# A change to a kernel

A Trainium2 kernel in Tile for eight cores. Each change is traced through the code before it is run; then its result is given, and at the end why.

## The inputs

From the reference program:

~~~python
kernel_name = 'mk_xattn_ffn_d1_seqx_r4_8832a4'
~~~

The reference program's inputs, by name, type and shape, before any split over the cores:

~~~text
x: bfloat16 [16, 128, 256]
ctx_1024: bfloat16 [16, 128, 256]
L0_xattn_w_q: bfloat16 [256, 256]
L0_xattn_b_q: bfloat16 [256]
L0_xattn_w_k: bfloat16 [256, 256]
L0_xattn_b_k: bfloat16 [256]
L0_xattn_w_v: bfloat16 [256, 256]
L0_xattn_b_v: bfloat16 [256]
L0_xattn_w_o: bfloat16 [256, 256]
L0_xattn_b_o: bfloat16 [256]
L0_ffn_W_fc: bfloat16 [1024, 256]
L0_ffn_W_proj: bfloat16 [256, 1024]
~~~

## The kernel

This version passes the check below.

~~~python
from contextlib import ExitStack
import concourse.tile as tile
from concourse import bass, mybir
from concourse.libnrt import (
    PhysicalAddress,
    get_dma_mask_from_physical,
    logical_to_physical_core_id,
)
CORES = 8
EPS = 1e-5
ALL = ("core_a", "core_b", "hbm")
def input_shard_spec():
    return {
        "x": (ALL, None, None), "ctx_1024": (ALL, None, None),
        "L0_ffn_W_fc": (ALL, None), "L0_ffn_W_proj": (None, ALL),
    }
def lif_thresholds(beta=0.9, steps=5):
    def count(y):
        mem, n = 0.0, 0
        for _ in range(steps):
            mem = beta * mem + y - (1.0 if mem > 1.0 else 0.0)
            n += mem > 1.0
        return n
    out = []
    for k in range(1, steps + 1):
        lo, hi = 0.0, 4.0
        for _ in range(80):
            mid = 0.5 * (lo + hi)
            lo, hi = (lo, mid) if count(mid) >= k else (mid, hi)
        out.append(lo)
    return out
def kernel(tc: tile.TileContext, ins: dict, outs: list) -> None:
    nc = tc.nc
    bf, f16, f32, i32 = mybir.dt.bfloat16, mybir.dt.float16, mybir.dt.float32, mybir.dt.int32
    Alu, Act = mybir.AluOpType, mybir.ActivationFunctionType
    P, D, H, F, NB = 128, 256, 16, 1024, 2
    S5 = 5.0
    out = outs[0]
    with (
        tc.sbuf_pool(name="const", bufs=1) as cp,
        tc.sbuf_pool(name="work", bufs=2) as wp,
        tc.psum_pool(name="psum", bufs=1) as ps,
    ):
        ring, taken = list(range(8)), [0]
        def bank(shape, dt=f32, at=None):
            if at is None:
                at = ring.pop(0)
                ring.append(at)
            taken[0] += 1
            return ps.tile(shape, dt, name=f"s{taken[0]}", offset=2048 * at)
        def vcopy(dst, src):
            nc.vector.tensor_copy(dst, src)
        def acopy(dst, src):
            nc.scalar.copy(dst, src)
        def mm(dst, lhsT, rhs, start=True, stop=True, **kw):
            nc.tensor.matmul(dst, lhsT=lhsT, rhs=rhs, start=start, stop=stop, **kw)
        with tc.manual_schedule(), ExitStack() as ctx_stack:
            def load(name, ap, shape):
                t = cp.tile(shape, bf, name=name)
                nc.sync.dma_start(out=t[:], in_=ap)
                return t
            def wload(n):
                return load(n, ins["L0_xattn_" + n][:, :].rearrange("(c p) d -> p c d", p=P), [P, 2, D])
            x = load("x_sb", ins["x"][:, :, :].rearrange("b s d -> s b d"), [P, NB, D])
            ctx = load("ctx_sb", ins["ctx_1024"][:, :, :].rearrange("b s d -> s b d"), [P, NB, D])
            wk, wq = wload("w_k"), wload("w_q")
            wfc = load("wfc", ins["L0_ffn_W_fc"][:, :], [P, 1, D])
            wpr = load("wpr", ins["L0_ffn_W_proj"][:, :].rearrange("(c p) f -> p c f", p=P), [P, 2, P])
            wv, wo = wload("w_v"), wload("w_o")
            bqk = cp.tile([P, D], bf, name="bqk")
            bv = cp.tile([P, D], bf, name="bv")
            bo = cp.tile([P, D], bf, name="bo")
            def bload(eng, t, i, n):
                eng.dma_start(out=t[i:i + 1, :], in_=ins["L0_xattn_" + n][:].unsqueeze(0))
            junk = cp.tile([P, D], bf, name="junk")
            nc.vector.memset(junk[:], 0.5)
            for t in (bqk, bv):
                nc.vector.memset(t[:].bitcast(mybir.dt.uint32), 0)
            ident = cp.tile([P, P], bf, name="ident")
            nc.gpsimd.memset(ident[:], 1.0)
            nc.gpsimd.affine_select(
                out=ident[:], in_=ident[:], pattern=[[1, P]], compare_op=Alu.is_equal,
                fill=0.0, base=0, channel_multiplier=-1,
            )
            pidx = cp.tile([P, 1], i32, name="pidx")
            nc.gpsimd.iota(pidx[:], pattern=[[0, 1]], base=0, channel_multiplier=1)
            bload(nc.gpsimd, bqk, 0, "b_k")
            bload(nc.gpsimd, bqk, 1, "b_q")
            bload(nc.gpsimd, bv, 0, "b_v")
            nc.gpsimd.dma_start(out=bo[:], in_=ins["L0_xattn_b_o"][:].unsqueeze(0).to_broadcast([P, D]))
            def warm(n, cols=D):
                wt = bank([P, D])
                for _ in range(n):
                    mm(wt[:, :cols], junk[:, :P], junk[:, :cols])
            warm(11)
            mhalf = cp.tile([P, 1], f32, name="mhalf")
            nc.vector.memset(mhalf[:], -0.5)
            V = cp.tile([P, NB, H + 2, 17], bf, name="V")
            nc.vector.memset(V[:, :, :, 16:17], 1.0)
            nc.vector.memset(V[:, :, H:, :], 1.0)
            pbit = cp.tile([P, 1], i32, name="pbit")
            nc.vector.tensor_scalar(pbit[:], pidx[:], 16, None, Alu.bitwise_and)
            mask = cp.tile([P, 2], f32, name="mask")
            nc.vector.tensor_scalar(mask[:, 1:2], pbit[:], 0.25 / 16, None, Alu.mult)
            nc.vector.tensor_scalar(mask[:, 0:1], mask[:, 1:2], -1.0, 0.25, Alu.mult, Alu.add)
            cen = cp.tile([P, 2, D], bf, name="cen")
            nc.vector.memset(cen[:], -1.0 / D)
            for c in range(2):
                nc.vector.tensor_scalar(cen[:, c, c * P:(c + 1) * P], ident[:], -1.0 / D, None, Alu.add)
            ident5 = cp.tile([P, P], bf, name="ident5")
            nc.vector.tensor_scalar(ident5[:], ident[:], S5, None, Alu.mult)
            wmine = cp.tile([P, 4, P], bf, name="wmine")
            wall = cp.tile([P, CORES, 4 * P], bf, name="wall")
            every = [cp.tile([P, CORES - 1, D], bf, name=f"every{b}") for b in range(NB)]
            cc = ctx_stack.enter_context(tc.collective(
                replica_groups=[list(range(CORES))], shared_outs=[t[:] for t in (wall, *every)], sems=1 + NB))
            stats = cp.tile([P, NB, 6], f32, name="stats")
            mv = cp.tile([P, NB, 2], f32, name="mv")
            rstd = cp.tile([P, NB], f32, name="rstd")
            xn = cp.tile([P, NB, D], bf, name="xn")
            xc = cp.tile([P, NB, D], bf, name="xc")
            for b in range(NB):
                nc.vector.bn_stats(stats[:, b, :], x[:, b, :])
                nc.vector.bn_aggr(mv[:, b, :], stats[:, b, :])
                nc.vector.tensor_scalar(rstd[:, b:b + 1], mv[:, b, 1:2], EPS, None, Alu.add)
                nc.gpsimd.tensor_tensor(rstd[:, b:b + 1], rstd[:, b:b + 1], mhalf[:], Alu.pow)
            def norm_apply(b):
                nc.vector.tensor_scalar(
                    xn[:, b, :], x[:, b, :], mv[:, b, 0:1], rstd[:, b:b + 1], Alu.subtract, Alu.mult
                )
            def transposed(dst, src, rs, cs, copy, at=None):
                pt = bank([P, len(cs), len(rs), P], bf, at)
                for i, c in enumerate(cs):
                    for j, r in enumerate(rs):
                        nc.tensor.transpose(pt[:, i, j, :], src[:, r, c * P:(c + 1) * P], ident[:])
                to = dst[:, cs[0]:cs[-1] + 1, rs[0] * P:(rs[-1] + 1) * P]
                if copy is None:
                    return lambda eng: eng(to, pt[:].rearrange("p c r q -> p c (r q)"))
                copy(to, pt[:].rearrange("p c r q -> p c (r q)"))
            def sq(name):
                return cp.tile([P, 2, D], bf, name=name)
            ctxT, xnT, wkT, wqT, wvT, woC = (
                sq(n) for n in ("ctxT", "xnT", "wkT", "wqT", "wvT", "woC"))
            K = cp.tile([P, 2, D], bf, name="K")
            Q = cp.tile([P, 2, 2, D], bf, name="Q")
            kept = {}
            def keep(name, b, shape, dt=bf):
                if (name, b) not in kept:
                    kept[name, b] = cp.tile(shape, dt, name=f"{name}{b}")
                return kept[name, b]
            def bsl(b):
                return slice(b * P, (b + 1) * P)
            def proj(pt, wT, actT, bias, b, c):
                mm(pt, bqk[:, c * P:(c + 1) * P], pick(bias), True, False)
                for k in range(2):
                    mm(pt, wT[:, k, c * P:(c + 1) * P], actT[:, k, bsl(b)], False, k == 1)
            def kproj(b, copy):
                kt = bank([P, 2, P])
                for c in range(2):
                    proj(kt[:, c, :], wkT, ctxT, 0, b, c)
                copy(K[:, :, bsl(b)], kt[:])
            def qproj(b, c, eng):
                qt = bank([P, P])
                proj(qt[:], wqT, xnT, 1, b, c)
                if eng == "v":
                    nc.vector.tensor_tensor(
                        Q[:, c, :, bsl(b)], qt[:].unsqueeze(1).to_broadcast([P, 2, P]),
                        mask[:].unsqueeze(2).to_broadcast([P, 2, P]), Alu.mult)
                else:
                    for i in range(2):
                        nc.scalar.mul(Q[:, c, i, bsl(b)], qt[:], mask[:, i:i + 1])
            def qproj_both(b):
                qt = bank([P, 2, P])
                for c in range(2):
                    proj(qt[:, c, :], wqT, xnT, 1, b, c)
                nc.vector.tensor_tensor(
                    Q[:, :, :, bsl(b)], qt[:].unsqueeze(2).to_broadcast([P, 2, 2, P]),
                    mask[:].unsqueeze(1).unsqueeze(3).to_broadcast([P, 2, 2, P]), Alu.mult)
            E = {}
            def scores(b, j):
                sc = bank([P, 2, 2, P])
                for c in range(2):
                    mm(sc[:, c, :, :], K[32 * j:32 * j + 32, c, bsl(b)], Q[32 * j:32 * j + 32, c, :, bsl(b)],
                       tile_position=(32 * j, 0))
                e = cp.tile([P, 2, 2, P], bf, name=f"e{b}{j}")
                nc.scalar.activation(e[:], sc[:], Act.Exp)
                E[b, j] = e
            def values():
                vt = bank([P, NB, D])
                for b in range(NB):
                    mm(vt[:, b, :], pick(0), bv[:], True, False)
                    for k in range(2):
                        mm(vt[:, b, :], ctxT[:, k, bsl(b)], wvT[:, k, :], False, k == 1)
                def scaled(b):
                    nc.vector.tensor_scalar(
                        V[:, b, 0:H, 0:16], vt[:, b, :].rearrange("p (h e) -> p h e", e=16), S5, None, Alu.mult)
                return scaled
            def pick(i):
                return ident[:, i:i + 1].to_broadcast([P, P])
            thetas = lif_thresholds()
            heads = cp.tile([P, 2, 8], bf, name="heads")
            for i, scale in enumerate((1.0 / 64, 1.0)):
                nc.gpsimd.memset(heads[:, i, :], scale)
            for base, step, sign in ((0, 16, -1), (15, 16, 1)):
                nc.gpsimd.affine_select(
                    out=heads[:], in_=heads[:], pattern=[[0, 2], [sign * step, 8]], compare_op=Alu.is_ge,
                    fill=0.0, base=base, channel_multiplier=-sign,
                )
            ones = cp.tile([P, 1], bf, name="ones")
            nc.gpsimd.memset(ones[:], 1.0)
            mean_w = cp.tile([P, 1], bf, name="mean_w")
            nc.gpsimd.memset(mean_w[:], 1.0 / D)
            transposed(ctxT, ctx, (0, 1), (0, 1), acopy)
            transposed(wkT, wk, (0, 1), (0, 1), acopy)
            norm_apply(0)
            transposed(wqT, wq, (0, 1), (0, 1), vcopy)
            transposed(xnT, xn, (0,), (0, 1), vcopy)
            norm_apply(1)
            kproj(0, acopy)
            bsum = cp.tile([P, 1], f32, name="bsum")
            mean = cp.tile([P, NB], f32, name="mean")
            xb = cp.tile([P, NB, D], f32, name="xb")
            nc.vector.reduce_sum(bsum[:], bo[:], axis=mybir.AxisListType.X)
            def add_bias(b):
                nc.gpsimd.tensor_tensor(xb[:, b, :], x[:, b, :], bo[:], Alu.add)
            def center(b):
                nc.gpsimd.tensor_tensor(
                    xc[:, b, :], xb[:, b, :], mean[:, b:b + 1].to_broadcast([P, D]), Alu.subtract)
            sqk = cp.tile([P, 2, D], bf, name="sqk")
            nc.gpsimd.tensor_tensor(sqk[:, :, bsl(0)], K[:, :, bsl(0)], K[:, :, bsl(0)], Alu.mult)
            nc.gpsimd.tensor_scalar(bsum[:], bsum[:], 1.0 / D, None, Alu.mult)
            nc.gpsimd.tensor_tensor(mean[:], mv[:, :, 0], bsum[:].to_broadcast([P, NB]), Alu.add)
            qproj(0, 0, "v")
            qproj(0, 1, "a")
            transposed(xnT, xn, (1,), (0, 1), vcopy)
            kproj(1, acopy)
            wmt = bank([P, 4, P], bf)
            for k in range(2):
                nc.tensor.transpose(wmt[:, k, :], wfc[:, 0, k * P:(k + 1) * P], ident[:])
                nc.tensor.transpose(wmt[:, 2 + k, :], wpr[:, k, :], ident[:])
            vcopy(wmine[:], wmt[:])
            transposed(wvT, wv, (0, 1), (0, 1), vcopy)
            inc = cc.remote_dma_broadcast_einops(
                wall[:], wmine[:].rearrange("p k f -> p (k f)"), remote_sem=cc.sems[0], repeat="R p f -> S p R f")
            cc.wait_inc(cc.sems[0], inc, acquire=[wall[:]])
            nc.gpsimd.tensor_tensor(sqk[:, :, bsl(1)], K[:, :, bsl(1)], K[:, :, bsl(1)], Alu.mult)
            for b in range(NB):
                add_bias(b)
                center(b)
            NORM_LIMIT = 8.0
            sqq = cp.tile([P, NB, 2, 2, P], bf, name="sqq")
            nc.vector.tensor_tensor(sqq[:, 0], Q[:, :, :, bsl(0)], Q[:, :, :, bsl(0)], Alu.mult)
            for j in range(4):
                scores(0, j)
            qt = bank([P, 2, P])
            for c in range(2):
                proj(qt[:, c, :], wqT, xnT, 1, 1, c)
            nc.vector.tensor_tensor(
                Q[:, :, :, bsl(1)], qt[:].unsqueeze(2).to_broadcast([P, 2, 2, P]),
                mask[:].unsqueeze(1).unsqueeze(3).to_broadcast([P, 2, 2, P]), Alu.mult)
            scale_values = values()
            nc.vector.tensor_tensor(sqq[:, 1], Q[:, :, :, bsl(1)], Q[:, :, :, bsl(1)], Alu.mult)
            scale_values(0)
            def center_wo():
                wct = bank([P, 2, D])
                for k in range(2):
                    for r in range(2):
                        mm(wct[:, k, :], wo[:, r, k * P:(k + 1) * P], cen[:, r, :], r == 0, r == 1)
                return wct
            norms_ps = bank([P, 66])
            norms = norms_ps[:, :64].rearrange("p (a c b h) -> p a c b h", a=2, c=2, b=NB)
            def norms_k(b):
                for c in range(2):
                    mm(norms[:, 0, c, b, :], sqk[:, c, bsl(b)], heads[:, 0, :])
            def norms_q(b):
                for c in range(2):
                    for i in range(2):
                        mm(norms[:, 1, c, b, :], sqq[:, b, c, i, :], heads[:, 1, :], i == 0, i == 1)
            norms_k(0)
            norms_q(0)
            wct = center_wo()
            for k in range(2):
                for r in range(2):
                    mm(norms_ps[:, 64 + k:65 + k], wo[:, r, k * P:(k + 1) * P], mean_w[:], r == 0, r == 1)
            norms_k(1)
            norms_q(1)
            scores(1, 0)
            scores(1, 1)
            acopy(woC[:], wct[:])
            within = cp.tile([P, 64], bf, name="within")
            counts = cp.tile([P, 1], bf, name="counts")
            count = cp.tile([1, 1], i32, name="count")
            wom = cp.tile([P, 2], bf, name="wom")
            nc.vector.tensor_scalar(
                within[:], norms_ps[:, :64], NORM_LIMIT, 0.0, Alu.is_le, Alu.add,
                accum_out=counts[:])
            scale_values(1)
            vcopy(wom[:], norms_ps[:, 64:])
            def safe_scores(b):
                for j in range(4):
                    sc = bank([P, 2, 2, P])
                    for c in range(2):
                        for i in range(2):
                            mm(sc[:, c, i, :], Q[32 * j:32 * j + 32, c, i, bsl(b)], K[32 * j:32 * j + 32, c, bsl(b)],
                               tile_position=(32 * j, 0))
                    top = wp.tile([P, 2, 2], f32, name="top")
                    nc.vector.reduce_max(top[:], sc[:], axis=mybir.AxisListType.X)
                    less = wp.tile([P, 2, 2, P], f32, name="less")
                    nc.vector.tensor_tensor(
                        less[:], sc[:], top[:].unsqueeze(3).to_broadcast([P, 2, 2, P]), Alu.subtract)
                    eb = wp.tile([P, 2, 2, P], bf, name="eb")
                    nc.scalar.activation(eb[:], less[:], Act.Exp)
                    et = bank([P, 2, 2, P], bf)
                    for c in range(2):
                        for i in range(2):
                            nc.tensor.transpose(et[:, c, i, :], eb[:, c, i, :], ident[:])
                    vcopy(E[b, j][:], et[:])
            fin = cp.tile([P, NB, D], bf, name="fin")
            atts, attTs, xcps, x2cs, x2s = {}, {}, {}, {}, {}
            rs, h2s, yss, inds, means = {}, {}, {}, {}, {}
            def weigh(b, half):
                at = bank([P, 2, 4, 3, 17])
                for jj in range(2):
                    j = 2 * half + jj
                    for c in range(2):
                        for i in range(2):
                            h = 8 * c + 2 * j + i
                            mm(at[:, c, 2 * jj + i], E[b, j][:, c, i, :], V[:, b, h:h + 3, :])
                return at[:, :, :, 0, :]
            def divide(b, half, at, between=lambda: None):
                att = atts[b] = keep("att", b, [P, 2, 2, 4, 16])
                rec = wp.tile([P, 2, 4], f32, name="rec")
                nc.vector.reciprocal(rec[:], at[:, :, :, 16])
                between()
                nc.vector.tensor_tensor(
                    att[:, :, half], at[:, :, :, 0:16], rec[:].unsqueeze(3).to_broadcast([P, 2, 4, 16]), Alu.mult)
            def attend(b, half):
                divide(b, half, weigh(b, half))
            def attend_T(b, copy):
                atp = bank([P, 2, P], bf)
                attf = atts[b][:].rearrange("p c n h e -> p (c n h e)")
                for k in range(2):
                    nc.tensor.transpose(atp[:, k, :], attf[:, k * P:(k + 1) * P], ident[:])
                attT = keep("attT", b, [P, 2, P])
                copy(attT[:], atp[:])
                attTs[b] = attT
            def center2_start(b):
                xcps[b] = [bank([P, P]) for _ in range(2)]
                for c in range(2):
                    cs = slice(c * P, (c + 1) * P)
                    mm(xcps[b][c][:], xc[:, b, cs], ident5[:], True, False)
            def center2(b, copies):
                x2c = wp.tile([P, 2, P], bf, name="x2c")
                for c in range(2):
                    for k in range(2):
                        mm(xcps[b][c][:], woC[:, k, c * P:(c + 1) * P], attTs[b][:, k, :], False, k == 1)
                    copies[c](x2c[:, c, :], xcps[b][c][:])
                x2cs[b] = x2c
            def variance(b):
                sqr = wp.tile([P, 2, P], bf, name="sqr")
                nc.gpsimd.tensor_tensor(sqr[:], x2cs[b][:], x2cs[b][:], Alu.mult)
                vb = bank([P, 2])
                for k in range(2):
                    mm(vb[:, 1:2], attTs[b][:, k, :], wom[:, k:k + 1], k == 0, k == 1)
                for c in range(2):
                    mm(vb[:, 0:1], sqr[:, c, :], mean_w[:], c == 0, c == 1)
                inv = wp.tile([P, 1], f32, name="inv")
                nc.vector.tensor_scalar(inv[:], vb[:, 0:1], EPS * S5 * S5, None, Alu.add)
                nc.vector.reciprocal(inv[:], inv[:])
                means[b] = wp.tile([P, 1], f32, name="mean2")
                nc.vector.tensor_scalar(means[b][:], vb[:, 1:2], 0.2, mean[:, b:b + 1], Alu.mult, Alu.add)
                return inv
            def residual(b, parts):
                for n in range(parts):
                    x2s[b, n] = bank([P, D // parts], at=X2[b] if n == 0 else ring.pop(0))
                    for c in range(n * 2 // parts, (n + 1) * 2 // parts):
                        lo = c * P - n * D // parts
                        mm(x2s[b, n][:, lo:lo + P], x2cs[b][:, c, :], ident[:], lo == 0, False)
            hidden_units = ((0, 3), (3, 6), (6, 8))
            def hidden(b, n, eng):
                lo, hi = hidden_units[n]
                if n == 0:
                    rs[b] = wp.tile([P, 8, P], bf, name="r")
                    h2s[b] = wp.tile([P, 8, P], bf, name="h2")
                hp = bank([P, hi - lo, P])
                for f in range(lo, hi):
                    for k in range(2):
                        mm(hp[:, f - lo, :], wall[:, f, k * P:(k + 1) * P], x2cs[b][:, k, :], k == 0, k == 1)
                if eng == "v":
                    nc.vector.tensor_scalar(rs[b][:, lo:hi, :], hp[:], 0.0, None, Alu.max)
                else:
                    nc.scalar.activation(rs[b][:, lo:hi, :], hp[:], Act.Relu)
            def square(b, n):
                lo, hi = hidden_units[n]
                nc.vector.tensor_tensor(h2s[b][:, lo:hi, :], rs[b][:, lo:hi, :], rs[b][:, lo:hi, :], Alu.mult)
            def drive(b, n, parts):
                lo, hi = n * D // parts, (n + 1) * D // parts
                y = bank([P, hi - lo])
                for f in range(8):
                    mm(y[:], h2s[b][:, f, :], wall[:, f, 2 * P + lo:2 * P + hi], f == 0, f == 7)
                yss[b, n] = y, lo, hi
            def drive_out(b, n, inv, eng):
                ps_y, lo, hi = yss[b, n]
                yss[b, n] = y = wp.tile([P, hi - lo], f16, name=f"y{b}{n}")
                if eng == "v":
                    nc.vector.tensor_scalar(y[:], ps_y[:], inv[:], None, Alu.mult)
                else:
                    nc.scalar.activation(y[:], ps_y[:], Act.Copy, scale=inv[:])
                inds[b, n] = wp.tile([P, 5, hi - lo], bf, name=f"ind{b}{n}"), lo, hi
            def spikes(b, n):
                for k, th in enumerate(lif_thresholds()):
                    nc.vector.tensor_scalar(inds[b, n][0][:, k, :], yss[b, n][:], th, None, Alu.is_gt)
            def add_spikes(b, n):
                ind, lo, hi = inds[b, n]
                for k in range(5):
                    mm(x2s[b, n][:], ident[:], ind[:, k, :], False, k == 4)
            def finish(b, n):
                _, lo, hi = inds[b, n]
                nc.vector.scalar_tensor_tensor(
                    fin[:, b, lo:hi], x2s[b, n][:], 0.2, means[b][:].to_broadcast([P, hi - lo]), Alu.mult, Alu.add)
            first = weigh(0, 0)
            count_ps = bank([1, 1])
            mm(count_ps[:], counts[:], ones[:])
            divide(0, 0, first, lambda: vcopy(count[:], count_ps[:]))
            attend(0, 1)
            scores(1, 2)
            scores(1, 3)
            X2 = ring[1], ring[0]
            del ring[:2]
            engines = [mybir.EngineType.PE, mybir.EngineType.Activation, mybir.EngineType.DVE]
            n_within = nc.values_load(count[:], engines=engines)
            with tc.If(n_within != 64 * P, preferred_fallthrough_block=False):
                for b in range(NB):
                    safe_scores(b)
                attend(0, 0)
                attend(0, 1)
            attend_T(0, vcopy)
            center2_start(0)
            warm(3)
            center2(0, (vcopy, acopy))
            attend(1, 0)
            attend(1, 1)
            hidden(0, 0, "a")
            hidden(0, 1, "a")
            attend_T(1, vcopy)
            hidden(0, 2, "a")
            center2_start(1)
            square(0, 0)
            square(0, 1)
            center2(1, (acopy, acopy))
            square(0, 2)
            residual(0, 1)
            t0 = variance(0)
            drive(0, 0, 1)
            drive_out(0, 0, t0, "a")
            spikes(0, 0)
            hidden(1, 0, "a")
            hidden(1, 1, "a")
            hidden(1, 2, "a")
            for n in range(3):
                square(1, n)
            residual(1, 2)
            t1 = variance(1)
            add_spikes(0, 0)
            finish(0, 0)
            drive(1, 0, 2)
            drive_out(1, 0, t1, "a")
            spikes(1, 0)
            drive(1, 1, 2)
            drive_out(1, 1, t1, "a")
            spikes(1, 1)
            add_spikes(1, 0)
            add_spikes(1, 1)
            finish(1, 0)
            finish(1, 1)
            dst = out[:, :, :].rearrange("(r b) s d -> s b r d", b=NB)
            for arm in tc.SwitchCoreId([mybir.EngineType.Pool, mybir.EngineType.SP], n=128):
                rank = arm.logical % CORES
                node = arm.logical - rank
                to = PhysicalAddress.from_phys(logical_to_physical_core_id(node))
                if rank == 0:
                    cc.wait_entry_barrier(synchronizes=[e[:] for e in every])
                    total = 0
                    for r in range(1, CORES):
                        frm = logical_to_physical_core_id(node + r)
                        total += bin(get_dma_mask_from_physical(frm, to.phys)).count("1")
                for b in range(NB):
                    if rank:
                        cc.remote_dma(
                            every[b][:, rank - 1, :], fin[:, b, :], remote_sem=cc.sems[1 + b],
                            pid=to.pnc, routing_id=to.rid,
                            dma_engine_mask=get_dma_mask_from_physical(arm.pa.phys, to.phys),
                        )
                    else:
                        nc.sync.dma_start(out=dst[:, b, 0, :], in_=fin[:, b, :])
                        cc.wait_inc(cc.sems[1 + b], total, acquire=[every[b][:]])
                        nc.sync.dma_start(out=dst[:, b, 1:, :], in_=every[b][:])
~~~

## The check

Each version is built for the chip and then run in the instruction-level simulator with its race detector on. The run must end, and the outputs must be finite and agree with the reference within bounds. A version can fail by a data race, a semaphore race, a deadlock, NaN or inf, wrong values, a read of memory that it has not written, or a refusal by the build. The simulator fills memory that was never written with NaN and refuses most reads of bytes that still belong to an earlier tile. Tile gives a tile its slot at its first write; tiles of one tag take their slots in the order in which the code first writes them, while other ready work may be reordered; a deadlock over slots is found when the kernel is built.

## Change 1, to the kernel above

~~~diff
--- before.py
+++ after.py
@@ -248,18 +248,18 @@
                 add_bias(b)
                 center(b)
             NORM_LIMIT = 8.0
-            sqq = cp.tile([P, NB, 2, 2, P], bf, name="sqq")
-            nc.vector.tensor_tensor(sqq[:, 0], Q[:, :, :, bsl(0)], Q[:, :, :, bsl(0)], Alu.mult)
+            sqq0 = cp.tile([P, 2, 2, P], bf, name="sqq0")
+            sqq1 = cp.tile([P, 2, P], bf, name="sqq1")
+            nc.vector.tensor_tensor(sqq0[:], Q[:, :, :, bsl(0)], Q[:, :, :, bsl(0)], Alu.mult)
             for j in range(4):
                 scores(0, j)
             qt = bank([P, 2, P])
             for c in range(2):
                 proj(qt[:, c, :], wqT, xnT, 1, 1, c)
-            nc.vector.tensor_tensor(
-                Q[:, :, :, bsl(1)], qt[:].unsqueeze(2).to_broadcast([P, 2, 2, P]),
-                mask[:].unsqueeze(1).unsqueeze(3).to_broadcast([P, 2, 2, P]), Alu.mult)
+            q1 = cp.tile([P, 2, P], bf, name="q1")
+            nc.vector.tensor_copy(q1[:], qt[:])
+            nc.vector.scalar_tensor_tensor(sqq1[:], q1[:], 1.0 / 16, q1[:], Alu.mult, Alu.mult)
             scale_values = values()
-            nc.vector.tensor_tensor(sqq[:, 1], Q[:, :, :, bsl(1)], Q[:, :, :, bsl(1)], Alu.mult)
             scale_values(0)
             def center_wo():
                 wct = bank([P, 2, D])
@@ -272,20 +272,17 @@
             def norms_k(b):
                 for c in range(2):
                     mm(norms[:, 0, c, b, :], sqk[:, c, bsl(b)], heads[:, 0, :])
-            def norms_q(b):
-                for c in range(2):
-                    for i in range(2):
-                        mm(norms[:, 1, c, b, :], sqq[:, b, c, i, :], heads[:, 1, :], i == 0, i == 1)
             norms_k(0)
-            norms_q(0)
+            for c in range(2):
+                for i in range(2):
+                    mm(norms[:, 1, c, 0, :], sqq0[:, c, i, :], heads[:, 1, :], i == 0, i == 1)
+            norms_k(1)
+            for c in range(2):
+                mm(norms[:, 1, c, 1, :], sqq1[:, c, :], heads[:, 1, :])
             wct = center_wo()
             for k in range(2):
                 for r in range(2):
                     mm(norms_ps[:, 64 + k:65 + k], wo[:, r, k * P:(k + 1) * P], mean_w[:], r == 0, r == 1)
-            norms_k(1)
-            norms_q(1)
-            scores(1, 0)
-            scores(1, 1)
             acopy(woC[:], wct[:])
             within = cp.tile([P, 64], bf, name="within")
             counts = cp.tile([P, 1], bf, name="counts")
@@ -294,8 +291,8 @@
             nc.vector.tensor_scalar(
                 within[:], norms_ps[:, :64], NORM_LIMIT, 0.0, Alu.is_le, Alu.add,
                 accum_out=counts[:])
-            scale_values(1)
-            vcopy(wom[:], norms_ps[:, 64:])
+            for i in range(2):
+                nc.vector.tensor_scalar(Q[:, :, i, bsl(1)], q1[:], mask[:, i:i + 1], None, Alu.mult)
             def safe_scores(b):
                 for j in range(4):
                     sc = bank([P, 2, 2, P])
@@ -423,8 +420,10 @@
             mm(count_ps[:], counts[:], ones[:])
             divide(0, 0, first, lambda: vcopy(count[:], count_ps[:]))
             attend(0, 1)
-            scores(1, 2)
-            scores(1, 3)
+            for j in range(4):
+                scores(1, j)
+            scale_values(1)
+            vcopy(wom[:], norms_ps[:, 64:])
             X2 = ring[1], ring[0]
             del ring[:2]
             engines = [mybir.EngineType.PE, mybir.EngineType.Activation, mybir.EngineType.DVE]
~~~

### Trace

1. The diff, hunk by hunk.
   - Hunk 1: `sqq` becomes `sqq0` [P,2,2,P] and `sqq1` [P,2,P]. A new SBUF tile `q1` takes a copy of `qt`. The masked write of Q for batch 1 and its square leave this place.
   - Hunk 2: `norms_q` is opened out. Batch 1 uses one matmul per `c` from `sqq1`. `norms_k(1)` moves ahead of `center_wo()`. `scores(1, 0)` and `scores(1, 1)` go from here.
   - Hunk 3: `scale_values(1)` and `vcopy(wom[:], ...)` leave, and two `tensor_scalar` writes of `Q[:, :, i, bsl(1)]` come in.
   - Hunk 4: all four `scores(1, j)` come after `attend(0, 1)`. Then come `scale_values(1)` and the copy of `wom`. PSUM banks from the ring are touched through the changed order.

2. Is `sqq1` the right value? `mask` is 0.25 in one of its two columns and 0 in the other, per partition: `pbit` is 0 or 16, and column 1 is 16 * 0.25/16 = 0.25 or 0. The old sum over `i` of Q squared is therefore q²/16. The new line computes `q1 * (1.0 / 16) * q1`, which is the same up to bf16 rounding of `q1`. `heads[:, 1, :]` holds scale 1.0 in both forms. The norm only feeds the test `NORM_LIMIT`, so the rounding matters little.

3. Are the new operands legal? `tensor_copy` reads PSUM f32 `qt` and writes bf16 SBUF. `scalar_tensor_tensor` takes `q1` twice, both inputs from partition 0 in SBUF, so the quadrants agree, as the Trainium skill's VectorE page asks. `tensor_scalar` takes `mask[:, i:i + 1]`, an f32 [P,1] operand, with output and input shaped [P,2,P]. These hold.

4. Who writes Q for batch 1 before its first read? The loop `for i in range(2)` fills `Q[:, :, i, bsl(1)]` for i = 0 and 1, both `c` halves. The first reads are in `scores(1, 0)`, later in the code, and in `safe_scores(1)`, later still. `sqq0` reads only `bsl(0)`. No hole is left.

5. Do the norm groups harm each other through the written-bits? All are in the bank of `norms_ps`. Each start clears the bank's bits, as the Trainium skill's PSUM page states. Batch 0's pair (i = 0, then i = 1) runs with nothing between, batch 1's groups are single matmuls, and the `mean_w` pairs run r = 0, 1 adjacent. No open group is cut.

6. The ring now, counted from 0. `warm` 0, `ctxT` 1, `wkT` 2, `wqT` 3, `xnT` 4, `kproj(0)` 5, `qproj` 6 and 7, `xnT` 0, `kproj(1)` 1, `wmt` 2, `wvT` 3, `scores(0, 0..3)` 4 to 7, `qt` 0, `vt` in `values()` 1, `norms_ps` 2, `wct` 3. Up to here both versions agree.

7. The passing version goes on: `scores(1, 0)` 4, `scores(1, 1)` 5, `weigh(0, 0)` 6, `count_ps` 7, `attend(0, 1)` 0, `scores(1, 2)` 1, `scores(1, 3)` 2. There, `scale_values(1)`, the last read of `vt` in bank 1, and `vcopy(wom...)`, the last read of `norms_ps` in bank 2, both stand before `scores(1, 2)`.

8. The changed version goes on: `weigh(0, 0)` 4, `count_ps` 5, `attend(0, 1)` 6, `scores(1, 0)` 7, `scores(1, 1)` 0, `scores(1, 2)` 1, `scores(1, 3)` 2. The banks of the last two are unchanged, yet the last reads moved behind them:
   - `for j in range(4): scores(1, j)`
   - `scale_values(1)` reads `vt[:, 1, :]` in bank 1
   - `vcopy(wom[:], norms_ps[:, 64:])` reads bank 2.

   At j = 2, the first write of the new tile at offset 2048 falls while `vt` is still owed a read. At j = 3 the same holds for `norms_ps` at offset 4096.

9. Do the other reuses hold? Bank 4 was `scores(0, 0)`, read by its Exp long before. Bank 5 was `scores(0, 1)`, 6 was `scores(0, 2)`, 7 was `scores(0, 3)`. Bank 0 was `qt`, now read by the copy into `q1`. After it the ring front is 3, 4, so `X2 = ring[1], ring[0]` is (4, 3), as before; `wct` in 3 was read by `acopy(woC...)`. The total count is the same, so everything after is unshifted.

10. Does the late read lead to a cycle? A tile gets its slot at its first write, and `vt` gives up its bytes only after all its accessors, `scale_values(1)` included. So `scores(1, 2)` on TensorE needs `scale_values(1)` on VectorE. Data alone gives no path back: `scale_values(1)` needs only the `vt` matmuls, and `vcopy(wom...)` only the `norms_ps` matmuls. With queues that advance independently, VectorE could run past the stalled TensorE.

11. The region is under `tc.manual_schedule()`, so the code's order is the order to be kept. If placement walks that order, the slot for `scores(1, 2)` is asked for before the instruction that frees it can be placed. That instruction sits behind the request: a slot deadlock found when the kernel is built. The body of `manual_schedule` is not printed, so whether another engine's later instructions may be placed past the blocked one is open.

12. If the write were instead placed without waiting, `scale_values(1)` would read bytes owned by the scores tile, a stale read. Reuse by tile release makes the wait the likelier form.

13. Does `V` for batch 1 matter earlier? `attend(0, half)` reads `V[:, 0, ...]` only, and `attend(1, 0)` comes after `scale_values(1)`. `wom` is first used in `variance(0)`. Both are in time for their own readers.

14. Weighing: arithmetic, operands and coverage close. The one real fault is banks 1 and 2 being first written by `scores(1, 2)` and `scores(1, 3)` ahead of the last reads of `vt` and `norms_ps`. The forecast is a build-time deadlock over slots. The remaining chance of a pass rests on step 10: no data cycle exists if engines are placed independently.

Verdict before the run: it deadlocks (chance of passing: 27 in 100).

### Result

The version passed the check.

## Why change 1 passed

A near version was refused by the build:

~~~text
AssertionError: scalar_tensor_tensor: in0 and in1 cannot both be in PSUM; an instruction reads at most one non-scalar input from PSUM (copy one to SBUF first)
~~~

From that version to this one:

~~~diff
--- before.py
+++ after.py
@@ -257,11 +257,8 @@
             for c in range(2):
                 proj(qt[:, c, :], wqT, xnT, 1, 1, c)
-            nc.vector.scalar_tensor_tensor(sqq1[:], qt[:], 1.0 / 16, qt[:], Alu.mult, Alu.mult)
-            def masked(c):
-                nc.vector.tensor_tensor(
-                    Q[:, c, :, bsl(1)], qt[:, c, :].unsqueeze(1).to_broadcast([P, 2, P]),
-                    mask[:].unsqueeze(2).to_broadcast([P, 2, P]), Alu.mult)
+            q1 = cp.tile([P, 2, P], bf, name="q1")
+            nc.vector.tensor_copy(q1[:], qt[:])
+            nc.vector.scalar_tensor_tensor(sqq1[:], q1[:], 1.0 / 16, q1[:], Alu.mult, Alu.mult)
             scale_values = values()
-            masked(0)
             scale_values(0)
             def center_wo():
@@ -295,5 +292,6 @@
                 within[:], norms_ps[:, :64], NORM_LIMIT, 0.0, Alu.is_le, Alu.add,
                 accum_out=counts[:])
-            masked(1)
+            for i in range(2):
+                nc.vector.tensor_scalar(Q[:, :, i, bsl(1)], q1[:], mask[:, i:i + 1], None, Alu.mult)
             def safe_scores(b):
                 for j in range(4):
~~~

The riskiest new order is the bank reuse. `vt` takes bank 1 and `norms_ps` bank 2; in the changed code `scores(1, 2)` and `scores(1, 3)` take these banks and are written before `scale_values(1)` and `vcopy(wom[:], norms_ps[:, 64:])` in the text. What likely keeps this right is that the two reads are Vector work needing only matmuls issued earlier (the `vt` and `norms_ps` groups), and the Vector work ahead of them from the copy into `q1` on (that copy, the square into `sqq1`, `scale_values(0)`, the test into `within`, the masked writes of Q from `q1`, the two divides and the copy of `count`) needs from TensorE only `qt`, `vt`, `norms_ps`, `weigh` and `count_ps`, all issued before `scores(1, 2)`. The later scores can therefore wait for the reads without a cycle. The pass shows that no slot deadlock was found.

The near version broke elsewhere. Its `scalar_tensor_tensor(sqq1[:], qt[:], 1.0 / 16, qt[:], ...)` took the PSUM tile `qt` as both tensor inputs, and the message refuses exactly that. The line `nc.vector.tensor_copy(q1[:], qt[:])` makes both inputs SBUF. The rule comes from the message, and the Trainium skill's PSUM page agrees: at most one tensor input from PSUM, the second otherwise reading as zeros on the chip without an error (not run here). The copy costs Q no accuracy: `mask` holds 0 or 0.25, so masking `q1` in bf16 is exact.

The trace in hindsight. Step 14 went wrong: it called the bank reuse a real fault and built the verdict on a condition that step 11 itself had left open. That condition was that under `tc.manual_schedule()` the request for `scores(1, 2)`'s bank stops everything written after it, including `scale_values(1)` on another engine. Nothing printed says this. Step 10 had already traced the data dependencies and found no path back from the late reads to the blocked write; that finding, together with a check that the Vector work ahead of those reads needs nothing from TensorE behind the blocked write, should have carried the forecast. Step 12's stale read was only a condition, and it does not arise: step 10 had the scores wait for the release of `vt`.

The bank counts of steps 6 to 9 recount correctly. Step 3 reached the right conclusion, but named only the quadrant rule; the rule that bears on `qt` and `q1` is the limit of one PSUM tensor input. Step 2 spoke of rounding only for the norm. `q1` also feeds Q, where the power-of-two mask keeps the result the same as masking first.

To carry over. When a PSUM tile's last read is moved behind a later tile's write to the same bank, look for a dependency path from that read back to the write before forecasting a deadlock. When a Vector operation squares a matmul result, check that at most one tensor input is in PSUM.
